# A change to a kernel

A Trainium2 kernel in raw Bass. Each change is traced through the code before it is run; then its result is given, and at the end why.

## The inputs

From the reference program:

~~~python
kernel_name = 'mk_xattn_ffn_d2_seqx_r4_b95a49'
~~~

The reference program's inputs, by name, type and shape:

~~~text
x: float32 [4, 512, 512]
ctx_512: float32 [4, 512, 128]
mask_SxS2_bk1: bool [512, 512]
mask_BxS2_bf0: bool [4, 512]
L0_xattn_Wq: float32 [128, 128]
L0_xattn_bq: float32 [128]
L0_xattn_Wk: float32 [128, 128]
L0_xattn_bk: float32 [128]
L0_ffn_w_gate: float32 [1408, 512]
L0_ffn_w_up: float32 [1408, 512]
L0_ffn_w_down: float32 [512, 1408]
L0_ffn_up_reorder_index: int32 [512]
L0_ffn_down_reorder_index: int32 [1408]
L1_xattn_Wq: float32 [2048, 512]
L1_xattn_w_kc_q: float32 [16, 128, 384]
L1_xattn_w_kc_kv: float32 [16, 128, 128]
L1_xattn_W_qr: float32 [16, 384, 64]
L1_xattn_W_kr: float32 [16, 128, 64]
L1_xattn_Wo: float32 [512, 2048]
L1_ffn_Wr: float32 [32, 512]
L1_ffn_U: float32 [32, 512, 16]
L1_ffn_V: float32 [32, 16, 512]
L1_ffn_attr: float32 [32, 32]
L1_ffn_Wa: float32 [1, 32]
~~~

## The kernel

This version passes the check below. Parts that the changes do not touch are left out, as marked.

~~~python
from contextlib import ExitStack
import numpy as np
import concourse.bass as bass
from concourse import mybir
P = 128
B, S, D = 4, 512, 512
T = B * S
NT = T // P
TPB = S // P
KC = D // P
DC = 128
FF = 1408
FC = FF // P
H = 16
HP = H // 2
R = 64
CQ = 384
QC = CQ // P
NP_ = B * HP
HALF = R
LN_EPS = 1e-5
# ... lines 22 to 35 left out
def ring(ctx, nc):
    def sb(name, shape, dt=F32):
        return ctx.enter_context(nc.sbuf_tensor(name, shape, dt))
    def ps(name, shape, dt=F32):
        return ctx.enter_context(nc.psum_tensor(name, shape, dt))
    def sem(name):
        return ctx.enter_context(nc.semaphore(name))
    return sb, ps, sem
# ... lines 44 to 49 left out
def after(eng, sem, value):
    if not isinstance(value, int) or value > 0:
        eng.wait_ge(sem, value)
# ... lines 53 to 58 left out
        sb, ps, _ = ring(ctx, nc)
# ... lines 60 to 67 left out
        stats = sb("a_stats", [P, NT, 6])
        mv = sb("a_mv", [P, NT, 2])
        var_eps = sb("a_vareps", [P, NT])
        m_half = sb("a_mhalf", [P, NT])
        qT = sb("a_qT", [P, S])
        kT = sb("a_kT", [P, B, S])
        neg_mean = sb("a_negmean", [P, NT])
        shift = sb("a_shift", [P, NT])
        unread = sb("a_unread", [P, D], BF16)
        xn = sb("a_xn", [P, 2, S])
        z = sb("a_z", [P, 2, S])
        prob = sb("a_prob", [P, 2, S])
# ... lines 80 to 83 left out
        ps_k = ps("a_psk", [P, 2, S])
        ps_s = ps("a_pss", [P, 2, S])
        ps_bias = ps("a_psbias", [P, 2, S])
        x_loaded = [sem(f"a_x_loaded{b}") for b in range(B)]
        w_loaded = sem("a_w_loaded")
        m_loaded = sem("a_m_loaded")
        halves = sem("a_halves")
        stats_done = sem("a_stats_done")
        rstd_done = sem("a_rstd_done")
# ... lines 93 to 104 left out
        x_done = sem("a_x_done")
# ... lines 106 to 110 left out
        block = ctx.enter_context(nc.Block())
        @block.sync
        def _(sp):
            sp.dma_start(wT[:, 0, :], d["L0_WqT"]).then_inc(w_loaded, 16)
            sp.dma_start(wT[:, 1, :], d["L0_WkT"]).then_inc(w_loaded, 16)
            sp.dma_start(bias_qk[:, 0:1], d["L0_xattn_bq"].rearrange("(p o) -> p o", o=1)).then_inc(w_loaded, 16)
            sp.dma_start(bias_qk[:, 1:2], d["L0_xattn_bk"].rearrange("(p o) -> p o", o=1)).then_inc(w_loaded, 16)
            sp.dma_start(ctxT[:], d["ctxT"]).then_inc(w_loaded, 16)
            x_rows = d["x"].rearrange("(n p) c -> p n c", p=P)
            for b in range(B):
                sp.dma_start(x_res[:, TPB * b:TPB * (b + 1), :], x_rows[:, TPB * b:TPB * (b + 1), :]).then_inc(x_loaded[b], 16)
                if b == 0:
                    sp.dma_start(mask8[:], d["attn_mask"].rearrange("(t p) l -> p t l", p=P)).then_inc(m_loaded, 16)
                    sp.dma_start(pad8[:], d["pad_mask"].rearrange("(o b) l -> o b l", o=1).broadcast_to([P, B, S])).then_inc(m_loaded, 16)
            sp.dma_start(w_in["idx"][:], d["down_idx"].rearrange("(c p) -> p c", p=P), allow_slow_non_contiguous=True).then_inc(w_in["idx_loaded"], 16)
            sp.dma_start(w_in["raw_d"][:], d["L0_ffn_w_down"].rearrange("(c p) k -> p c k", p=P)).then_inc(w_in["down_loaded"], 16)
            clear_stale(sp)
# ... lines 128 to 144 left out
                pool.tensor_scalar(tok["neg_mean"][:, tiles], tok["sum"][:, tiles], -1.0 / D, 0.0, ALU.mult, ALU.add).then_inc(tok_means, 1)
# ... lines 146 to 265 left out
SLOTS = 4
SCALES_SLOT = (2 * FC + 9) % SLOTS
def stage_quantize(nc, sem, clear_stale, d, scr, x_res, rstd, tok, w_guT, w_dT, scale_rows, ident_b, qT, out_scale, w_in):
    N = 2 * FC
    with ExitStack() as ctx:
        sb, ps, _ = ring(ctx, nc)
# ... lines 272 to 280 left out
        neg_mean, tok_sq = tok["neg_mean"], tok["sq"]
        unread = sb("w_unread", [P, D], BF16)
        var_eps = sb("w_vareps", [P, NT])
        m_half = sb("w_mhalf", [P, NT])
# ... lines 285 to 287 left out
        ps_t = ps("w_pst", [P, SLOTS, 1024], BF16)
# ... lines 289 to 299 left out
        halves = sem("w_halves")
        squared = sem("w_squared")
        var_done = sem("w_var_done")
        rstd_done = sem("w_rstd_done")
# ... lines 304 to 308 left out
        rows_loaded = sem("w_rows_loaded")
# ... lines 310 to 334 left out
        TOPS = ((0, 2), (2, 7), (7, 14), (14, N))
# ... lines 336 to 366 left out
        block = ctx.enter_context(nc.Block())
# ... lines 368 to 410 left out
        def _(pool):
            pool.memset(m_half[:], -0.5).then_inc(halves, 1)
            pool.memset(identf[:], 0.0).then_inc(ids, 1)
            pool.memset(ident_b[:], 0.0).then_inc(ids, 1)
            pool.wait_ge(ids, 2)
            for m in (identf, ident_b):
                pool.affine_select(out=m[:], in_=m[:], compare_op=ALU.not_equal, fill=1.0, base=0,
                                   pattern=[[-1, P]], channel_multiplier=1).then_inc(ids, 1)
            for n in range(NT):
                pool.wait_ge(scaled, n + 1)
                pool.tensor_scalar(raw[:, n, :], x_res[:, n, :], neg_mean[:, n:n + 1], 1.0, ALU.add, ALU.mult).then_inc(centred, 1)
            pool.wait_ge(halves, 1)
            pool.wait_ge(var_done, 1)
            pool.tensor_tensor(rstd[:], var_eps[:], m_half[:], ALU.pow).then_inc(rstd_done, 1)
# ... lines 425 to 515 left out
        def _(dve):
# ... lines 517 to 570 left out
            for o in range(ALL + 3):
# ... lines 572 to 587 left out
                    shift_item(o)
                if 0 < o <= ALL:
                    round_item(o - 1)
# ... lines 591 to 597 stand in the diff
        up = sb("g_up", [P, 2, FF])
        big = sb("g_big", [P, 2, FF], BF16)
        hq = sb("g_hq", [P, 2, FF], BF16)
        hqT = sb("g_hqT", [P, 2, FC, P], BF16)
# ... lines 602 to 604 left out
        ps_g = ps("g_psg", [P, 3, 512])
        ps_u = ps("g_psu", [P, 3, 512])
        ps_t = ps("g_pst", [P, 1024], BF16)
# ... lines 608 to 624 left out
        x_done = sem("g_x_done")
        CH = ((0, 512), (512, 1024), (1024, FF))
        TURNS = ((0, 8), (8, FC))
# ... lines 628 to 632 left out
            return 0 <= n < NT
        block = ctx.enter_context(nc.Block())
        @block.sync
# ... lines 636 to 645 stand in the diff
                if runs(n - 1):
                    m = n - 1
                    if runs(n - 3):
                        pool.wait_ge(hrounded, n - 2)
                    pool.wait_ge(silu_done, m + 1)
                    pool.wait_ge(up_out, m + 1)
                    pool.tensor_tensor(gate[:, m % 3, :], gate[:, m % 3, :], up[:, m % 2, :], ALU.mult).then_inc(prod_done, 1)
                if runs(n - 4):
                    m = n - 4
                    pool.wait_ge(y_out, m + 1)
                    pool.tensor_tensor(x_res[:, m, :], x_res[:, m, :], y[:, m % 2, :], ALU.add).then_inc(x_done, 1)
            steps(step)
# ... lines 658 to 718 left out
        def _(dve):
            def step(n):
# ... lines 721 to 741 left out
                if runs(n - 1):
# ... lines 743 to 750 left out
                    dve.tensor_scalar(htop[:, m % 3, 3:4], htop[:, m % 3, 2:3], ROUNDER, None, ALU.mult).then_inc(htops, 1)
            steps(step)
            dve.wait_ge(x_done, NT)
def weight_buffers(sb, sem):
    return {
        "idx": sb("w_idx", [P, FC], I32),
        "raw": sb("w_raw", [P, 2 * FC, D]),
        "raw_d": sb("w_rawd", [P, KC, FF]),
        "idx_loaded": sem("w_idx_loaded"),
        "gathered": sem("w_gathered"),
        "down_loaded": sem("w_down_loaded"),
    }
def scratch(nc, name, shape):
    return nc.dram_tensor(name, shape, F32).ap()
def one(a, n):
# ... lines 766 to 928 stand in the diff
        kv = sb("l_kv", [P, 2, TPB, DC], F32R)
        q_st = sb("l_qst", [P, 2, 2, S], F32R)
        k_pair = sb("l_kpair", [P, 2, S], F32R)
        k_st = sb("l_kst", [P, 2, 2, 2, S], F32R)
# ... lines 933 to 942 stand in the diff
        m_half = sb("l_mhalf", [P, 1])
        x_rstd = sb("l_xrstd", [P, 1])
        nmax = sb("l_nmax", [P, 4])
        rsum = sb("l_rsum", [P, 4])
        rinv = sb("l_rinv", [P, 4])
        ps_s = ps("l_pss", [P, 2, S])
        ps_p = ps("l_psp", [P, 2, S])
        ps_qk = ps("l_psqk", [P, S])
        ps_c = ps("l_psc", [P, 2, S])
        ps_o = ps("l_pso", [P, D])
        w_loaded = [sem(f"l_w_loaded{s}") for s in range(2)]
        xT_loaded = [sem(f"l_xT_loaded{c}") for c in range(KC)]
        kvT_loaded = sem("l_kvT_loaded")
        kv_loaded = [sem(f"l_kv_loaded{c}") for c in range(TPB)]
        pv_mm = sem("l_pv_mm")
        out_loaded = [sem(f"l_out_loaded{s}") for s in range(2)]
        x_loaded = [sem(f"l_x_loaded{s}") for s in range(2)]
        x_stats = sem("l_x_stats")
        half_made = sem("l_half_made")
        rstd_done = sem("l_rstd_done")
        x_normed = sem("l_x_normed")
        x_turned = sem("l_x_turned")
        x_hi = sem("l_x_hi")
# ... lines 966 to 971 stand in the diff
        k_mm = sem("l_k_mm")
        q_hi = sem("l_q_hi")
        q_lo = sem("l_q_lo")
# ... lines 975 to 981 left out
        normed = sem("l_normed")
# ... lines 983 to 989 left out
        def flat(a):
            letters = "bcdefg"[:len(a.shape) - 1]
            return a.rearrange(f"p {' '.join(letters)} -> p ({' '.join(letters)})").bitcast(F32)
# ... lines 993 to 1003 left out
        def lagged(n, j, lag):
            at = j - lag
            if isinstance(n, int) and n == 0 and at < 0:
                return None
            if at >= UNITS:
                return None
            return at
        def next_pair(n, j):
# ... lines 1012 to 1017 stand in the diff
            return 2 * n + j // 8, j % 8
        def turned_next(n, j):
            if j % UNITS == 8:
# ... lines 1021 to 1026 left out
        def out_step(n, j):
            at = j - OUT_LAG
# ... lines 1029 to 1034 left out
        block = ctx.enter_context(nc.Block())
        @block.sync
        def _(sp):
            def load_pair(slot, h):
                sp.dma_start(flat(a_w[:, slot]), one(scr["a"], h)).then_inc(w_loaded[slot], 16)
                sp.dma_start(flat(kr_w[:, slot]), one(scr["kr"], h)).then_inc(w_loaded[slot], 16)
            def load_values(b, c):
                sp.dma_start(kv[:, :, c, :].bitcast(F32), one(scr["kv"], b).rearrange("p (a t c) -> p a t c", a=2, t=TPB)[:, :, c, :]).then_inc(kv_loaded[c], 16)
# ... lines 1043 to 1053 left out
            def load_tokens(b):
                for c in range(KC):
                    sp.dma_start(flat(xT[:, c]), one(scr["xT"], b)[:, c * 2 * S:(c + 1) * 2 * S]).then_inc(xT_loaded[c], 16)
            xT_tiles = scr["xT"].rearrange("b p (c a t n) -> b t p c a n", c=KC, a=2, t=TPB)
            def load_next(b, t):
                if not isinstance(b, int) or b or t >= 2:
                    sp.wait_ge(x_normed, TPB * b + t - 1)
                sp.dma_start(x_raw[:, t % 2, :], one(x2, b + 1)[t]).then_inc(x_loaded[t % 2], 16)
            def store_next(b, t):
                sp.wait_ge(x_lo, TPB * b + t + 1)
                sp.dma_start(one(xT_tiles, b + 1)[t].rearrange("p c a n -> p (c a) n"), xT_next[:].rearrange("p c a n -> p (c a) n").bitcast(F32)).then_inc(x_stored, 16)
            def load_keys(b):
# ... lines 1066 to 1080 stand in the diff
                    if not (first and p == 0):
                        move_keys(g, p % 2)
                    if p == HP - 1 and not last:
                        sp.wait_ge(k_mm, HP * (b + 1))
                        load_keys(b + 1)
                    if not (last and p >= HP - 2):
                        sp.wait_ge(q_mm, g + 1)
                        load_pair(p % 2, (p + 2) % HP)
# ... lines 1089 to 1120 left out
            for t in range(TPB):
                sp.wait_ge(added, (4 * B - 1) * TPB + t + 1)
                sp.dma_start(x3[B - 1, t], acc[:, t, :]).then_inc(acc_stored[t], 16)
            for t in range(TPB):
                sp.wait_ge(acc_stored[t], 16 * B)
            clear_stale(sp)
        @block.gpsimd
        def _(pool):
            def unit(n, j):
                if j < UNITS:
                    pool.wait_ge(rinv_done, UNITS * n + j + 1)
                    pool.tensor_tensor(prob[:, j % 4, :], prob[:, j % 4, :], rinv[:, j % 4:j % 4 + 1].broadcast_to([P, S]), ALU.mult).then_inc(normed, 1)
                k, i = ahead(n, j)
                if i == 2:
# ... lines 1135 to 1141 stand in the diff
            def keys(p, slot):
                after(pe, q_lo, 2 * p)
                pe.wait_ge(w_loaded[slot], 32 * (p // 2 + 1))
                pe.wait_ge(kvT_loaded, 16 * (p // HP + 1))
                for m, (x, y) in enumerate(((0, 0), (0, 1), (1, 0))):
                    ins = pe.matmul(ps_qk[:], kr_w[:, slot, x, :], kvT[:, y, :], start=(m == 0), stop=(m == 2))
                ins.then_inc(k_mm, 1)
            def queries(p, slot, c):
                if c == 0:
                    pe.wait_ge(k_lo, p + 1)
                pe.wait_ge(xT_loaded[c], 16 * (p // HP + 1))
                for m, (x, y) in enumerate(((0, 0), (0, 1), (1, 0))):
                    ins = pe.matmul(ps_qk[:], a_w[:, slot, x, c, :], xT[:, c, y, :], start=(c == 0 and m == 0), stop=(c == KC - 1 and m == 2))
                if c == KC - 1:
                    ins.then_inc(q_mm, 1)
            def unit(n, j):
                u = UNITS * n + j
                if j < UNITS:
# ... lines 1160 to 1166 left out
                    for x in range(2):
                        ins = pe.matmul(ps_s[:, j % 2, :], q_st[:, pair % 2, h, t * P:(t + 1) * P], k_st[:, pair % 2, h, x, :],
# ... lines 1169 to 1189 left out
                if (at := out_step(n, j)) is not None:
# ... lines 1191 to 1198 left out
                    for k, x, y in products[4 * (step - 1):4 * step] if step else ():
                        slot = (QUAD * quad + k) % HEADS
                        ins = pe.matmul(ps_o[:], cT[:, slot, x, t * P:(t + 1) * P], out_w[:, quad % 2, k, y, :], start=((k, x, y) == products[0]), stop=((k, x, y) == products[-1]))
# ... lines 1202 to 1207 left out
                if i == 6:
                    pe.wait_ge(x_normed, k + 1)
                    pe.wait_ge(q_lo, 2 * (4 * n + j // 8 + 1) + 2)
                    for c in range(KC):
                        ins = pe.transpose(ps_qk[:, c * P:(c + 1) * P], xn[:, c * P:(c + 1) * P], ident[:])
                    ins.then_inc(x_turned, 1)
                if j % 8 == 0 and next_pair(n, j) is not None and not (isinstance(n, int) and n == 0 and j == 0):
                    if (done := turned_next(n, j)) is not None:
                        pe.wait_ge(x_lo, done)
                    keys(*next_pair(n, j))
            def prepare(p, slot, i):
                if i == 2:
                    queries(p, slot, 0)
# ... lines 1221 to 1230 stand in the diff
            def keep_queries(p, slot):
                act.wait_ge(q_mm, p + 1)
                after(act, s_mm, 8 * (p - 1))
                for h in range(2):
                    rows = slice(h * R, (h + 1) * R)
                    act.activation(q_st[rows, slot, h, :], ps_qk[rows, :], ACT.Copy).then_inc(q_hi, 1)
            def keep_keys(p, slot):
                act.wait_ge(k_mm, p + 1)
                if not isinstance(p, int) or p >= 1:
                    act.wait_ge(k_moved[1 - slot], 64 * ((p - 1) // 2 + 1))
                act.activation(k_pair[:, 0, :], ps_qk[:], ACT.Copy).then_inc(k_hi, 1)
            def prepare(p, slot, i):
                if i == 1:
                    keep_keys(p, slot)
                if i == 4:
                    keep_queries(p, slot)
            def unit(n, j):
                u = UNITS * n + j
                if (at := lagged(n, j, TURN_LAG)) is not None:
                    act.wait_ge(turned, u - TURN_LAG + 1)
                    g = HEADS * n + at // 4
                    if at % 4 == 0:
                        after(act, pv_mm, TPB * (g - 1))
                    act.activation(pT[:, (at // 4) % 2, 0, :, (at % 4) * P:(at % 4 + 1) * P],
                                   ps_p[:, at % 2, :].rearrange("p (c n) -> p c n", n=P), ACT.Copy).then_inc(pT_hi, 1)
                if j < UNITS:
                    act.wait_ge(max_done, u + 1)
                    after(act, turned, u - 3)
                    act.activation(prob[:, j % 4, :], ps_s[:, j % 2, :], ACT.Exp, bias=nmax[:, j % 4:j % 4 + 1],
                                   accum_out=rsum[:, j % 4:j % 4 + 1]).then_inc(exp_done, 1)
# ... lines 1261 to 1266 stand in the diff
                    prepare(np[0], np[1], j % 8)
                k, i = ahead(n, j)
                if i == 7:
# ... lines 1270 to 1277 stand in the diff
            def keep_queries(p, slot):
                for h in range(2):
                    rows, other = slice(h * R, (h + 1) * R), slice((1 - h) * R, (2 - h) * R)
                    dve.wait_ge(q_hi, 2 * p + h + 1)
                    dve.tensor_tensor(q_st[other, slot, h, :], ps_qk[rows, :], q_st[rows, slot, h, :].bitcast(F32), ALU.subtract).then_inc(q_lo, 1)
            def keep_keys(p):
                dve.wait_ge(k_hi, p + 1)
                dve.tensor_tensor(k_pair[:, 1, :], ps_qk[:], k_pair[:, 0, :].bitcast(F32), ALU.subtract).then_inc(k_lo, 1)
            def prepare(p, slot, i):
                if i == 1:
                    keep_keys(p)
                if i == 4:
                    keep_queries(p, slot)
# ... lines 1291 to 1293 left out
            def unit(n, j):
# ... lines 1295 to 1311 left out
                if j % 4 == 3 and (at := out_step(n, j - 1)) is not None:
# ... lines 1313 to 1316 left out
                    dve.wait_ge(added, TPB * q_index + t) if not isinstance(n, int) or n or quad or t else None
                    dve.tensor_tensor(acc[:, t, :], ps_o[:], acc[:, t, :], ALU.add).then_inc(added, 1)
                if (np := next_pair(n, j)) is not None:
                    prepare(np[0], np[1], j % 8)
                if i == 1:
                    dve.wait_ge(x_loaded[j // 8], 16 * (n + 1))
                    dve.bn_stats(stats[:], x_raw[:, j // 8, :]).then_inc(x_stats, 1)
                    past(dve, x_stats, 3 * k + 1, ticks)
                    dve.bn_aggr(mv[:], stats[:]).then_inc(x_stats, 1)
                    dve.wait_ge(x_stats, 3 * k + 2)
                    dve.tensor_scalar(var_eps[:], mv[:, 1:2], LN_EPS, None, ALU.add).then_inc(x_stats, 1)
                if i == 7:
                    dve.wait_ge(x_hi, k + 1)
                    dve.tensor_tensor(xT_next[:, :, 1, :], ps_qk[:].rearrange("p (c n) -> p c n", n=P), xT_next[:, :, 0, :].bitcast(F32), ALU.subtract).then_inc(x_lo, 1)
                if i == 3:
# ... lines 1332 to 1340 stand in the diff
TOP = 2
def stage_routed_experts(nc, sem, clear_stale, d, x_in, out, ident):
    with ExitStack() as ctx:
        sb, ps, _ = ring(ctx, nc)
# ... lines 1345 to 1356 left out
        xn = sb("e_xn", [P, D])
        stats = sb("e_stats", [P, 2, 6])
        mv = sb("e_mv", [P, 2, 2])
        var_eps = sb("e_vareps", [P, 2])
        rstd = sb("e_rstd", [P, 2])
        xT = sb("e_xT", [P, 2, KC, 2, P], F32R)
# ... lines 1363 to 1373 left out
        ps_t = ps("e_pst", [P, 2, D])
        ps_s = ps("e_pss", [P, 2, D])
        ps_h = ps("e_psh", [P, 2, E * RE])
        ps_v = ps("e_psv", [P, 2, D])
        w_loaded = [sem(f"e_w_loaded{i}") for i in range(3)]
        a_loaded = sem("e_a_loaded")
        x_loaded = [sem(f"e_x_loaded{b}") for b in range(B)]
# ... lines 1381 to 1385 left out
        stats_done = sem("e_stats_done")
        rstd_done = sem("e_rstd_done")
        normed = sem("e_normed")
        x_turned = sem("e_x_turned")
# ... lines 1390 to 1415 left out
        block = ctx.enter_context(nc.Block())
# ... lines 1417 to 1440 left out
        def _(pool):
            pool.iota(order[:], pattern=[[1, E]], base=0, channel_multiplier=0, allow_small_or_imprecise_dtypes=True).then_inc(setup, 1)
            pool.memset(eps[:], -0.5).then_inc(setup, 1)
            pool.wait_ge(setup, 2)
            def invert_std(n, s):
                pool.wait_ge(stats_done, 3 * (n + 1))
                pool.tensor_tensor(rstd[:, s:s + 1], var_eps[:, s:s + 1], eps[:, 0:1], ALU.pow).then_inc(rstd_done, 1)
            for n in range(2):
                invert_std(n, n)
            def step(n, s):
                if runs(n, 2):
                    invert_std(n + 2, s)
            steps(pool, step)
# ... lines 1454 to 1642 left out
    sin, cos = np.repeat(np.sin(angle), 2, axis=-1), np.repeat(np.cos(angle), 2, axis=-1)
# ... lines 1644 to 1654 left out
class Stages:
# ... lines 1656 to 1658 left out
    def sem(self, name):
        self.shared.append(self.lasting.enter_context(self.nc.semaphore(name)))
        return self.shared[-1]
    def run(self, build, *args):
        before, stale = self.held, self.used
        self.held, self.used = ExitStack(), []
        def sem(name):
            self.used.append(self.held.enter_context(self.nc.semaphore(name)))
            return self.used[-1]
        build(self.nc, sem, lambda sp: clear(sp, stale), *args)
        before.close()
# ... lines 1670 to 1672 left out
            def _(sp):
                clear(sp, self.used + self.shared)
        self.held.close()
        self.lasting.close()
def program(nc, d, out):
    stages = Stages(nc)
    with ExitStack() as ctx:
        sb, _, _ = ring(ctx, nc)
        ident = sb("ident", [P, P])
        scr = {
            "x2": scratch(nc, "s_x2", [T, D]),
            "x3": scratch(nc, "s_x3", [T, D]),
            "kv": scratch(nc, "s_kv", [B, P, 2 * TPB * DC]),
            "kvT": scratch(nc, "s_kvT", [B, P, 2 * S]),
            "a": scratch(nc, "s_a", [HP, P, 2 * KC * P]),
            "kr": scratch(nc, "s_kr", [HP, P, 2 * P]),
# ... lines 1689 to 1720 stand in the diff
    def rows_by_chunks(a):
        return a.reshape(H, QC, P, -1).transpose(0, 2, 1, 3).reshape(H, P, -1)
    parts = {
# ... lines 1724 to 1734 left out
def kernel(**inputs):
# ... lines 1736 to 1740 left out
    cos, sin = latent_tables()
# ... lines 1742 to 1772 left out
~~~

## The check

Each version is built for the chip and then run in the instruction-level simulator with its race detector on. The run must end, and the outputs must be finite and agree with the reference within bounds. A version can fail by a data race, a semaphore race, a deadlock, NaN or inf, wrong values, a read of memory that it has not written, or a refusal by the build. The simulator fills memory that was never written with NaN and refuses most reads of bytes that still belong to an earlier tile. The race detector takes semaphore waits and drains, with what follows from them, as order. Queue order serves between TensorE's matmuls and transposes, except in the row-tile case below; on another engine it does not order a compute instruction's write after an earlier compute instruction's read, whatever the distance. It also counts as data races, when nothing orders them, two engines on one PSUM bank and 32-partition quadrant, reads included; two matmuls from different row tiles of one tiling mode into one bank and quadrant; and two Pool instructions in which different Q7 cores both read or both write the same 16 partitions, the cores being counted from each operand's start partition. A wait on an engine's compute instruction covers its earlier compute instructions. Most reads of SBUF or PSUM bytes last written under another tensor's name are refused, padding included.

## Change 1, to the kernel above

~~~diff
--- before.py
+++ after.py
@@ -591,7 +591,7 @@
                 heads(o)
             dve.wait_ge(tok_scales, 4)
             dve.wait_ge(rounded, ALL)
-def stage_quantized_gated(nc, sem, clear_stale, d, x_res, w_guT, w_dT, scale_rows, ident_b, qT, out_scale, x_out, x_stored, load_next):
+def stage_quantized_gated(nc, sem, clear_stale, d, x_res, w_guT, w_dT, scale_rows, ident_b, qT, out_scale, x_out, x_stored, load_next, hand_over):
     with ExitStack() as ctx:
         sb, ps, _ = ring(ctx, nc)
         gate = sb("g_gate", [P, 3, FF])
@@ -636,10 +636,16 @@
         def _(sp):
             load_next(sp)
             x_rows = x_out.rearrange("(n p) c -> p n c", p=P)
-            for b in range(B):
+            for b in range(B - 1):
                 sp.wait_ge(x_done, TPB * (b + 1))
                 sp.dma_start(x_rows[:, TPB * b:TPB * (b + 1), :], x_res[:, TPB * b:TPB * (b + 1), :]).then_inc(x_stored, 16)
+                if b == 0:
+                    hand_over(sp)
             clear_stale(sp)
+            for n in range(NT - TPB, NT):
+                sp.wait_ge(x_done, n + 1)
+                sp.dma_start(x_rows[:, n, :], x_res[:, n, :]).then_inc(x_stored, 16)
+            sp.wait_ge(x_stored, 16 * (B - 1 + TPB))
         @block.gpsimd
         def _(pool):
             def step(n):
@@ -766,163 +772,37 @@
     names = "bcdefg"[:len(a.shape) - 1]
     spaced = " ".join(names)
     return a[bass.ds(n, 1)].rearrange(f"a {spaced} -> (a {names[0]}) {spaced[2:]}") if not isinstance(n, int) else a[n]
-def head_buffers(sb, sem):
+def latent_buffers(sb, sem):
     return {
-        "kv": sb("p_kv", [P, NT, DC]),
-        "cos": sb("p_cos", [P, TPB, DC]),
-        "sin": sb("p_sin", [P, TPB, DC]),
-        "kv_loaded": sem("p_kv_loaded"),
-        "x_stored": sem("p_x_stored"),
+        "kv_rows": sb("l_kvrows", [P, NT, DC]),
+        "cos": sb("l_cos", [P, TPB, DC]),
+        "sin": sb("l_sin", [P, TPB, DC]),
+        "kr_raw": sb("l_krraw", [P, HP, P]),
+        "a_w": sb("l_aw", [P, 2, 2, KC, P], F32R),
+        "acc": sb("l_acc", [P, TPB, D]),
+        "rows_loaded": sem("l_rows_loaded"),
+        "kr_loaded": sem("l_kr_loaded"),
+        "a_loaded": sem("l_a_loaded"),
+        "x_loaded": sem("l_first_x_loaded"),
+        "x_stored": sem("l_x2_stored"),
     }
-def load_heads(sp, d, h_in):
-    sp.dma_start(h_in["kv"][:], d["ctx"].rearrange("(n p) c -> p n c", p=P)).then_inc(h_in["kv_loaded"], 16)
-    sp.dma_start(h_in["cos"][:], d["rope_cos"].rearrange("(n p) c -> p n c", p=P)).then_inc(h_in["kv_loaded"], 16)
-    sp.dma_start(h_in["sin"][:], d["rope_sin"].rearrange("(n p) c -> p n c", p=P)).then_inc(h_in["kv_loaded"], 16)
-def stage_prepare(nc, sem, clear_stale, d, scr, x_res, mean, rstd, ident, h_in):
-    with ExitStack() as ctx:
-        sb, ps, _ = ring(ctx, nc)
-        kv, cos, sin, kv_loaded = h_in["kv"], h_in["cos"], h_in["sin"], h_in["kv_loaded"]
-        rot = sb("p_rot", [P, TPB, DC])
-        kvs = sb("p_kvs", [P, 2, 2, TPB, DC], F32R)
-        kvTs = sb("p_kvTs", [P, 2, 2, S], F32R)
-        kr_raw = sb("p_krraw", [P, HP, P])
-        kr = sb("p_kr", [P, HP, 2, P], F32R)
-        xn = sb("p_xn", [P, 2, D])
-        xT = sb("p_xT", [P, 4, KC, 2, P], F32R)
-        stats = sb("p_stats", [P, NT, 6])
-        mv = sb("p_mv", [P, NT, 2])
-        var_eps = sb("p_vareps", [P, NT])
-        m_half = sb("p_mhalf", [P, NT])
-        ps_t = ps("p_pst", [P, 2, 512])
-        ps_k = ps("p_psk", [P, 2, 512])
-        rope_done = sem("p_rope_done")
-        kv_hi = sem("p_kv_hi")
-        kv_lo = sem("p_kv_lo")
-        kv_turned = sem("p_kv_turned")
-        kvT_hi = sem("p_kvT_hi")
-        kvT_lo = sem("p_kvT_lo")
-        kv_stored = [sem(f"p_kv_stored{s}") for s in range(2)]
-        kvT_stored = [sem(f"p_kvT_stored{s}") for s in range(2)]
-        kr_loaded = sem("p_kr_loaded")
-        kr_hi = sem("p_kr_hi")
-        kr_lo = sem("p_kr_lo")
-        kr_stored = sem("p_kr_stored")
-        halves = sem("p_halves")
-        stats_done = sem("p_stats_done")
-        rstd_done = sem("p_rstd_done")
-        normed = sem("p_normed")
-        x_turned = sem("p_x_turned")
-        x_hi = sem("p_x_hi")
-        x_lo = sem("p_x_lo")
-        xT_stored = sem("p_xT_stored")
-        block = ctx.enter_context(nc.Block())
-        @block.sync
-        def _(sp):
-            xT_dram = scr["xT"].rearrange("b p (c a t n) -> b t p c a n", c=KC, a=2, t=TPB)
-            sp.dma_start(kr_raw[:], d["kr_pairs"].rearrange("h p n -> p h n")).then_inc(kr_loaded, 16)
-            for n in range(TPB):
-                sp.wait_ge(x_lo, n + 1)
-                sp.dma_start(xT_dram[0][n].rearrange("p c a n -> p (c a) n"),
-                             xT[:, n].rearrange("p c a n -> p (c a) n").bitcast(F32)).then_inc(xT_stored, 16)
-                if n == 1:
-                    sp.wait_ge(kr_lo, 1)
-                    sp.dma_start(scr["kr"].rearrange("h p n -> p h n"), kr[:].rearrange("p h a n -> p h (a n)").bitcast(F32)).then_inc(kr_stored, 16)
-            for b in range(B):
-                sp.wait_ge(kv_lo, b + 1)
-                sp.dma_start(scr["kv"][b], kvs[:, b % 2].rearrange("p a t c -> p (a t c)").bitcast(F32)).then_inc(kv_stored[b % 2], 16)
-                sp.wait_ge(kvT_lo, b + 1)
-                sp.dma_start(scr["kvT"][b], kvTs[:, b % 2].rearrange("p a l -> p (a l)").bitcast(F32)).then_inc(kvT_stored[b % 2], 16)
-            clear_stale(sp)
-            sp.wait_ge(h_in["x_stored"], 16 * B)
-            sp.wait_ge(kr_stored, 16)
-            sp.wait_ge(xT_stored, 16 * TPB)
-            for s in range(2):
-                sp.wait_ge(kv_stored[s], 16 * B // 2)
-                sp.wait_ge(kvT_stored[s], 16 * B // 2)
-        @block.gpsimd
-        def _(pool):
-            pool.memset(m_half[:], -0.5).then_inc(halves, 1)
-            pool.wait_ge(halves, 1)
-            pool.wait_ge(stats_done, 2 * TPB + 2)
-            pool.tensor_tensor(rstd[:, :TPB], var_eps[:, :TPB], m_half[:, :TPB], ALU.pow).then_inc(rstd_done, 1)
-            pool.wait_ge(kv_loaded, 48)
-            for b in range(B):
-                rows = kv[:, TPB * b:TPB * (b + 1), :]
-                after(pool, rope_done, 4 * b)
-                pool.tensor_tensor(rot[:, :, :DC // 2], rows[:, :, DC // 2:], sin[:, :, :DC // 2], ALU.mult).then_inc(rope_done, 1)
-                pool.tensor_tensor(rot[:, :, DC // 2:], rows[:, :, :DC // 2], sin[:, :, DC // 2:], ALU.mult).then_inc(rope_done, 1)
-                pool.wait_ge(rope_done, 4 * b + 2)
-                pool.tensor_tensor(rows, rows, cos[:], ALU.mult).then_inc(rope_done, 1)
-                pool.wait_ge(rope_done, 4 * b + 3)
-                pool.tensor_tensor(rows, rows, rot[:], ALU.add).then_inc(rope_done, 1)
-        @block.tensor
-        def _(pe):
-            for n in range(TPB):
-                pe.wait_ge(normed, n + 1)
-                after(pe, x_lo, n - 1)
-                for c in range(KC):
-                    ins = pe.transpose(ps_t[:, n % 2, c * P:(c + 1) * P], xn[:, n % 2, c * P:(c + 1) * P], ident[:])
-                ins.then_inc(x_turned, 1)
-            for b in range(B):
-                pe.wait_ge(rope_done, 4 * b + 4)
-                after(pe, kvT_lo, b - 1)
-                for t in range(TPB):
-                    ins = pe.transpose(ps_k[:, b % 2, t * P:(t + 1) * P], kv[:, TPB * b + t, :], ident[:])
-                ins.then_inc(kv_turned, 1)
-        @block.scalar
-        def _(act):
-            for n in range(TPB):
-                act.wait_ge(x_turned, n + 1)
-                act.activation(xT[:, n, :, 0, :], ps_t[:, n % 2, :].rearrange("p (c n) -> p c n", n=P), ACT.Copy).then_inc(x_hi, 1)
-                if n == 0:
-                    act.wait_ge(kr_loaded, 16)
-                    act.activation(kr[:, :, 0, :], kr_raw[:], ACT.Copy).then_inc(kr_hi, 1)
-            for b in range(B):
-                s = b % 2
-                act.wait_ge(rope_done, 4 * b + 4)
-                after(act, kv_stored[s], 16 * (b // 2))
-                act.activation(kvs[:, s, 0], kv[:, TPB * b:TPB * (b + 1), :], ACT.Copy).then_inc(kv_hi, 1)
-                act.wait_ge(kv_turned, b + 1)
-                after(act, kvT_stored[s], 16 * (b // 2))
-                act.activation(kvTs[:, s, 0, :], ps_k[:, s, :], ACT.Copy).then_inc(kvT_hi, 1)
-        @block.vector
-        def _(dve):
-            for n in range(TPB):
-                dve.bn_stats(stats[:, n, :], x_res[:, n, :]).then_inc(stats_done, 1)
-            for n in range(TPB):
-                dve.wait_ge(stats_done, n + 1)
-                dve.bn_aggr(mv[:, n, :], stats[:, n, :]).then_inc(stats_done, 1)
-            dve.wait_ge(stats_done, 2 * TPB)
-            dve.tensor_scalar(var_eps[:, :TPB], mv[:, :TPB, 1], LN_EPS, None, ALU.add).then_inc(stats_done, 1)
-            dve.tensor_copy(mean[:, :TPB], mv[:, :TPB, 0]).then_inc(stats_done, 1)
-            dve.wait_ge(rstd_done, 1)
-            dve.wait_ge(stats_done, 2 * TPB + 2)
-            for n in range(TPB + 1):
-                if n < TPB:
-                    after(dve, x_turned, n - 1)
-                    dve.tensor_scalar(xn[:, n % 2, :], x_res[:, n, :], mean[:, n:n + 1], rstd[:, n:n + 1], ALU.subtract, ALU.mult).then_inc(normed, 1)
-                if n >= 1:
-                    m = n - 1
-                    dve.wait_ge(x_hi, m + 1)
-                    dve.tensor_tensor(xT[:, m, :, 1, :], ps_t[:, m % 2, :].rearrange("p (c n) -> p c n", n=P),
-                                      xT[:, m, :, 0, :].bitcast(F32), ALU.subtract).then_inc(x_lo, 1)
-                if n == 1:
-                    dve.wait_ge(kr_hi, 1)
-                    dve.tensor_tensor(kr[:, :, 1, :], kr_raw[:], kr[:, :, 0, :].bitcast(F32), ALU.subtract).then_inc(kr_lo, 1)
-            for b in range(B):
-                s = b % 2
-                dve.wait_ge(kv_hi, b + 1)
-                dve.tensor_tensor(kvs[:, s, 1], kv[:, TPB * b:TPB * (b + 1), :], kvs[:, s, 0].bitcast(F32), ALU.subtract).then_inc(kv_lo, 1)
-                dve.wait_ge(kvT_hi, b + 1)
-                dve.tensor_tensor(kvTs[:, s, 1, :], ps_k[:, s, :], kvTs[:, s, 0, :].bitcast(F32), ALU.subtract).then_inc(kvT_lo, 1)
-def stage_latent_attention(nc, sem, clear_stale, d, scr, x_out, ident):
+def load_latent(sp, d, scr, l_in):
+    sp.dma_start(l_in["kv_rows"][:], d["ctx"].rearrange("(n p) c -> p n c", p=P)).then_inc(l_in["rows_loaded"], 16)
+    sp.dma_start(l_in["cos"][:], d["rope_cos"].rearrange("(n p) c -> p n c", p=P)).then_inc(l_in["rows_loaded"], 16)
+    sp.dma_start(l_in["sin"][:], d["rope_sin"].rearrange("(n p) c -> p n c", p=P)).then_inc(l_in["rows_loaded"], 16)
+    sp.dma_start(l_in["kr_raw"][:], d["kr_pairs"].rearrange("h p n -> p h n")).then_inc(l_in["kr_loaded"], 16)
+    for h in range(2):
+        sp.dma_start(l_in["a_w"][:, h].rearrange("p a c n -> p (a c n)").bitcast(F32), scr["a"][h]).then_inc(l_in["a_loaded"], 16)
+def stage_latent_attention(nc, sem, clear_stale, d, scr, x_out, ident, l_in):
     UNITS, HEADS, ITERS = 32, 8, B * H // 8
     TURN_LAG, PV_LAG, OUT_LAG = 2, 6, 23
     QUAD = 4
     with ExitStack() as ctx:
         sb, ps, _ = ring(ctx, nc)
         out_w = sb("l_outw", [P, 2, QUAD, 2, D], F32R)
-        a_w = sb("l_aw", [P, 2, 2, KC, P], F32R)
+        a_w, acc, kv_rows, kr_raw = l_in["a_w"], l_in["acc"], l_in["kv_rows"], l_in["kr_raw"]
+        cos, sin = l_in["cos"], l_in["sin"]
+        rot = sb("l_rot", [P, TPB, DC])
         kr_w = sb("l_krw", [P, 2, 2, P], F32R)
         xT = sb("l_xT", [P, KC, 2, S], F32R)
         kvT = sb("l_kvT", [P, 2, S], F32R)
@@ -933,10 +813,14 @@
         prob = sb("l_prob", [P, 4, S])
         pT = sb("l_pT", [P, 2, 2, TPB, S], F32R)
         cT = sb("l_cT", [P, HEADS, 2, S], F32R)
-        acc = sb("l_acc", [P, TPB, D])
         x_raw = sb("l_xraw", [P, 2, D])
         xn = sb("l_xn", [P, D])
         xT_next = sb("l_xTnext", [P, KC, 2, P], F32R)
+        first_stats = sb("l_firststats", [P, TPB, 6])
+        first_mv = sb("l_firstmv", [P, TPB, 2])
+        first_var = sb("l_firstvar", [P, TPB])
+        first_rstd = sb("l_firstrstd", [P, TPB])
+        first_half = sb("l_firsthalf", [P, TPB])
         stats = sb("l_stats", [P, 6])
         mv = sb("l_mv", [P, 2])
         var_eps = sb("l_vareps", [P, 1])
@@ -966,6 +850,23 @@
         x_lo = sem("l_x_lo")
         x_stored = sem("l_x_stored")
         ticks = sem("l_ticks")
+        rope_done = sem("l_rope_done")
+        kr_hi = sem("l_kr_hi")
+        kr_lo = sem("l_kr_lo")
+        kr_stored = sem("l_kr_stored")
+        rows_hi = sem("l_rows_hi")
+        rows_lo = sem("l_rows_lo")
+        rows_turned = sem("l_rows_turned")
+        cols_hi = sem("l_cols_hi")
+        cols_lo = sem("l_cols_lo")
+        rows_stored = sem("l_rows_stored")
+        cols_stored = sem("l_cols_stored")
+        first_stats_done = sem("l_first_stats_done")
+        first_rstd_done = sem("l_first_rstd_done")
+        first_normed = sem("l_first_normed")
+        first_turned = sem("l_first_turned")
+        first_hi = sem("l_first_hi")
+        first_lo = sem("l_first_lo")
         acc_loaded = [sem(f"l_acc_loaded{t}") for t in range(TPB)]
         acc_stored = [sem(f"l_acc_stored{t}") for t in range(TPB)]
         q_mm = sem("l_q_mm")
@@ -1012,6 +913,12 @@
             if j >= UNITS or (isinstance(n, int) and n == ITERS - 1 and j >= UNITS - 8):
                 return None
             return n * 4 + j // 8 + 1, (j // 8 + 1) % 2
+        kr_parts = cT[:, 6:8].rearrange("p h a n -> p (h a n)").rearrange("p (h a n) -> p h a n", h=HP, a=2)
+        first_banks = [ps_s[:, 0, :], ps_s[:, 1, :], ps_p[:, 0, :], ps_p[:, 1, :]]
+        def rows_parts(b, part):
+            return kv[:, part] if b == 0 else cT[:, b - 1, part, :].rearrange("p (t c) -> p t c", t=TPB)
+        def cols_parts(b, part):
+            return kvT[:, part, :] if b == 0 else cT[:, 2 + b, part, :]
         def ahead(n, j):
             if j >= 2 * 8 or (isinstance(n, int) and n >= ITERS - 2):
                 return None, None
@@ -1066,15 +973,25 @@
                 sp.dma_start(flat(kvT), one(scr["kvT"], b)).then_inc(kvT_loaded, 16)
             x2 = scr["x2"].rearrange("(b t p) c -> b t p c", b=B, p=P)
             x3 = x_out.rearrange("(b t p) c -> b t p c", b=B, p=P)
-            load_keys(0)
-            load_pair(0, 0)
-            load_tokens(0)
-            load_pair(1, 1)
+            sp.sem_inc(kvT_loaded, 16)
+            for s in range(2):
+                sp.sem_inc(w_loaded[s], 32)
+            for c in range(TPB):
+                sp.sem_inc(kv_loaded[c], 16)
+                sp.sem_inc(acc_loaded[c], 16)
+            for c in range(KC):
+                sp.sem_inc(xT_loaded[c], 16)
             move_keys(0, 0)
-            for c in range(TPB):
-                load_values(0, c)
-            for t in range(TPB):
-                sp.dma_start(acc[:, t, :], x2[0, t]).then_inc(acc_loaded[t], 16)
+            sp.wait_ge(kr_lo, 2)
+            sp.dma_start(scr["kr"].rearrange("h p n -> p h n"), kr_parts.rearrange("p h a n -> p h (a n)").bitcast(F32)).then_inc(kr_stored, 16)
+            for b in range(1, B):
+                sp.wait_ge(rows_lo, b + 1)
+                sp.dma_start(scr["kv"][b], flat(cT[:, b - 1])).then_inc(rows_stored, 16)
+                sp.wait_ge(cols_lo, b + 1)
+                sp.dma_start(scr["kvT"][b], flat(cT[:, 2 + b])).then_inc(cols_stored, 16)
+            sp.wait_ge(kr_stored, 16)
+            sp.wait_ge(rows_stored, 16 * (B - 1))
+            sp.wait_ge(cols_stored, 16 * (B - 1))
             def batch(b, first=False, last=False):
                 for p in range(HP):
                     g = HP * b + p
@@ -1135,7 +1052,21 @@
                     pool.wait_ge(x_stats, 3 * k + 3)
                     pool.tensor_tensor(x_rstd[:], var_eps[:], m_half[:], ALU.pow).then_inc(rstd_done, 1)
             pool.memset(m_half[:], -0.5).then_inc(half_made, 1)
-            pool.wait_ge(half_made, 1)
+            pool.memset(first_half[:], -0.5).then_inc(half_made, 1)
+            pool.wait_ge(half_made, 2)
+            pool.wait_ge(l_in["rows_loaded"], 48)
+            for b in range(B):
+                rows = kv_rows[:, TPB * b:TPB * (b + 1), :]
+                after(pool, rope_done, 4 * b)
+                pool.tensor_tensor(rot[:, :, :DC // 2], rows[:, :, DC // 2:], sin[:, :, :DC // 2], ALU.mult).then_inc(rope_done, 1)
+                pool.tensor_tensor(rot[:, :, DC // 2:], rows[:, :, :DC // 2], sin[:, :, DC // 2:], ALU.mult).then_inc(rope_done, 1)
+                if b == 0:
+                    pool.wait_ge(first_stats_done, 2 * TPB + 1)
+                    pool.tensor_tensor(first_rstd[:], first_var[:], first_half[:], ALU.pow).then_inc(first_rstd_done, 1)
+                pool.wait_ge(rope_done, 4 * b + 2)
+                pool.tensor_tensor(rows, rows, cos[:], ALU.mult).then_inc(rope_done, 1)
+                pool.wait_ge(rope_done, 4 * b + 3)
+                pool.tensor_tensor(rows, rows, rot[:], ALU.add).then_inc(rope_done, 1)
             iterations(pool, unit, 0)
         @block.tensor
         def _(pe):
@@ -1221,10 +1152,30 @@
                 elif i == 3:
                     for c in range(1, KC):
                         queries(p, slot, c)
+            def turn_rows(b):
+                pe.wait_ge(rope_done, 4 * b + 4)
+                after(pe, cols_lo, b - 1)
+                for t in range(TPB):
+                    ins = pe.transpose(ps_c[:, b % 2, t * P:(t + 1) * P], kv_rows[:, TPB * b + t, :], ident[:])
+                ins.then_inc(rows_turned, 1)
+            for t in range(TPB):
+                pe.wait_ge(first_normed, t + 1)
+                for c in range(KC):
+                    ins = pe.transpose(first_banks[t][:, c * P:(c + 1) * P], prob[:, t, c * P:(c + 1) * P], ident[:])
+                ins.then_inc(first_turned, 1)
+            turn_rows(0)
+            pe.wait_ge(kr_lo, 1)
+            pe.wait_ge(cols_lo, 1)
             keys(0, 0)
+            turn_rows(1)
+            pe.wait_ge(l_in["a_loaded"], 32)
+            pe.wait_ge(first_lo, TPB)
             for i in range(8):
                 prepare(0, 0, i)
             keys(1, 1)
+            for b in range(2, B):
+                turn_rows(b)
+            pe.wait_ge(rows_lo, 1)
             iterations(pe, unit, OUT_LAG)
         @block.scalar
         def _(act):
@@ -1261,6 +1212,10 @@
                 if j % 4 == 2 and (at := lagged(n, j, PV_LAG + 4)) is not None:
                     g = HEADS * n + at // 4
                     act.wait_ge(pv_mm, TPB * (g + 1))
+                    if isinstance(n, int) and n == 0 and at // 4 == 0:
+                        act.wait_ge(kr_stored, 16)
+                        act.wait_ge(rows_stored, 16 * (B - 1))
+                        act.wait_ge(cols_stored, 16 * (B - 1))
                     after(act, out_mm, TPB * (UNITS // 16 * n + at // 16))
                     act.activation(cT[:, (at // 4) % HEADS, 0, :], ps_c[:, (at // 4) % 2, :], ACT.Copy).then_inc(c_hi, 1)
                 if (np := next_pair(n, j)) is not None:
@@ -1270,8 +1225,27 @@
                     act.wait_ge(x_turned, k + 1)
                     after(act, x_stored, 16 * k)
                     act.activation(xT_next[:, :, 0, :], ps_qk[:].rearrange("p (c n) -> p c n", n=P), ACT.Copy).then_inc(x_hi, 1)
-            for i in range(8):
-                prepare(0, 0, i)
+            def split_rows(b):
+                act.wait_ge(rope_done, 4 * b + 4)
+                act.activation(rows_parts(b, 0), kv_rows[:, TPB * b:TPB * (b + 1), :], ACT.Copy).then_inc(rows_hi, 1)
+            def split_cols(b):
+                act.wait_ge(rows_turned, b + 1)
+                act.activation(cols_parts(b, 0), ps_c[:, b % 2, :], ACT.Copy).then_inc(cols_hi, 1)
+            act.wait_ge(l_in["kr_loaded"], 16)
+            act.activation(kr_w[:, :, 0, :], kr_raw[:, :2, :], ACT.Copy).then_inc(kr_hi, 1)
+            act.activation(kr_parts[:, :, 0, :], kr_raw[:], ACT.Copy).then_inc(kr_hi, 1)
+            for t in range(TPB):
+                act.wait_ge(first_turned, t + 1)
+                act.activation(xT[:, :, 0, t * P:(t + 1) * P], first_banks[t].rearrange("p (c n) -> p c n", n=P), ACT.Copy).then_inc(first_hi, 1)
+            split_cols(0)
+            split_rows(0)
+            prepare(0, 0, 1)
+            split_rows(1)
+            split_cols(1)
+            prepare(0, 0, 4)
+            for b in range(2, B):
+                split_rows(b)
+                split_cols(b)
             iterations(act, unit, PV_LAG + 5)
         @block.vector
         def _(dve):
@@ -1332,9 +1306,41 @@
                     dve.wait_ge(rstd_done, k + 1)
                     after(dve, x_turned, k)
                     dve.tensor_scalar(xn[:], x_raw[:, j // 8, :], mv[:, 0:1], x_rstd[:], ALU.subtract, ALU.mult).then_inc(x_normed, 1)
+            def split_rows(b):
+                dve.wait_ge(rows_hi, b + 1)
+                dve.tensor_tensor(rows_parts(b, 1), kv_rows[:, TPB * b:TPB * (b + 1), :], rows_parts(b, 0).bitcast(F32), ALU.subtract).then_inc(rows_lo, 1)
+            def split_cols(b):
+                dve.wait_ge(cols_hi, b + 1)
+                dve.tensor_tensor(cols_parts(b, 1), ps_c[:, b % 2, :], cols_parts(b, 0).bitcast(F32), ALU.subtract).then_inc(cols_lo, 1)
             dve.sem_inc(out_mm, TPB)
-            for i in range(8):
-                prepare(0, 0, i)
+            dve.wait_ge(l_in["x_loaded"], 16)
+            for t in range(TPB):
+                dve.bn_stats(first_stats[:, t, :], acc[:, t, :]).then_inc(first_stats_done, 1)
+            for t in range(TPB):
+                dve.wait_ge(first_stats_done, t + 1)
+                dve.bn_aggr(first_mv[:, t, :], first_stats[:, t, :]).then_inc(first_stats_done, 1)
+            dve.wait_ge(first_stats_done, 2 * TPB)
+            dve.tensor_scalar(first_var[:], first_mv[:, :, 1], LN_EPS, None, ALU.add).then_inc(first_stats_done, 1)
+            dve.wait_ge(kr_hi, 1)
+            dve.tensor_tensor(kr_w[:, :, 1, :], kr_raw[:, :2, :], kr_w[:, :, 0, :].bitcast(F32), ALU.subtract).then_inc(kr_lo, 1)
+            dve.wait_ge(first_rstd_done, 1)
+            for t in range(TPB):
+                dve.tensor_scalar(prob[:, t, :], acc[:, t, :], first_mv[:, t, 0:1], first_rstd[:, t:t + 1], ALU.subtract, ALU.mult).then_inc(first_normed, 1)
+            for t in range(TPB):
+                dve.wait_ge(first_hi, t + 1)
+                dve.tensor_tensor(xT[:, :, 1, t * P:(t + 1) * P], first_banks[t].rearrange("p (c n) -> p c n", n=P),
+                                  xT[:, :, 0, t * P:(t + 1) * P].bitcast(F32), ALU.subtract).then_inc(first_lo, 1)
+            split_cols(0)
+            split_rows(0)
+            prepare(0, 0, 1)
+            split_rows(1)
+            split_cols(1)
+            prepare(0, 0, 4)
+            dve.wait_ge(kr_hi, 2)
+            dve.tensor_tensor(kr_parts[:, :, 1, :], kr_raw[:], kr_parts[:, :, 0, :].bitcast(F32), ALU.subtract).then_inc(kr_lo, 1)
+            for b in range(2, B):
+                split_rows(b)
+                split_cols(b)
             iterations(dve, unit, OUT_LAG + 1)
 E = 32
 RE = 16
@@ -1689,32 +1695,31 @@
             "b": scratch(nc, "s_b", [H, P, 2 * D]),
             "xT": scratch(nc, "s_xT", [B, P, 2 * KC * S]),
         }
-        if True:
+        with ExitStack() as late:
             with ExitStack() as first:
-                sb1, _, _ = ring(first, nc)
-                tok = {"sum": sb1("tok_sum", [P, NT]), "neg_mean": sb1("tok_negmean", [P, NT]), "sq": sb1("tok_sq", [P, NT])}
-                x_res = sb1("x_res", [P, NT, D])
-                mean = sb1("mean", [P, NT])
-                rstd = sb1("rstd", [P, NT])
-                with ExitStack() as gated:
-                    def far(name, shape, dt=F32):
-                        return gated.enter_context(nc.sbuf_tensor(name, shape, dt, side="right"))
-                    with ExitStack() as loads:
-                        sb_in, _, _ = ring(loads, nc)
-                        w_in = weight_buffers(sb_in, stages.sem)
-                        stages.run(stage_masked_attention, d, x_res, mean, rstd, ident, tok, w_in)
-                        w_guT = far("w_guT", [P, KC, 2 * FF], BF16)
-                        w_dT = far("w_dT", [P, FC, D], BF16)
-                        scale_rows = far("scale_rows", [P, 2 * FF + D])
-                        ident_b = far("ident_b", [P, P], BF16)
-                        qT = far("tokens_qT", [P, NT, KC, P], BF16)
-                        out_scale = far("out_scale", [P, NT])
-                        stages.run(stage_quantize, d, scr, x_res, rstd, tok, w_guT, w_dT, scale_rows, ident_b, qT, out_scale, w_in)
-                    h_in = head_buffers(sb1, stages.sem)
-                    stages.run(stage_quantized_gated, d, x_res, w_guT, w_dT, scale_rows, ident_b, qT, out_scale,
-                          scr["x2"], h_in["x_stored"], lambda sp: load_heads(sp, d, h_in))
-                stages.run(stage_prepare, d, scr, x_res, mean, rstd, ident, h_in)
-            stages.run(stage_latent_attention, d, scr, scr["x3"], ident)
+                def far(name, shape, dt=F32):
+                    return first.enter_context(nc.sbuf_tensor(name, shape, dt, side="right"))
+                tok = {"sum": far("tok_sum", [P, NT]), "neg_mean": far("tok_negmean", [P, NT]), "sq": far("tok_sq", [P, NT])}
+                x_res = far("x_res", [P, NT, D])
+                mean = far("mean", [P, NT])
+                rstd = far("rstd", [P, NT])
+                with ExitStack() as loads:
+                    sb_in, _, _ = ring(loads, nc)
+                    w_in = weight_buffers(sb_in, stages.sem)
+                    stages.run(stage_masked_attention, d, x_res, mean, rstd, ident, tok, w_in)
+                    w_guT = far("w_guT", [P, KC, 2 * FF], BF16)
+                    w_dT = far("w_dT", [P, FC, D], BF16)
+                    scale_rows = far("scale_rows", [P, 2 * FF + D])
+                    ident_b = far("ident_b", [P, P], BF16)
+                    qT = far("tokens_qT", [P, NT, KC, P], BF16)
+                    out_scale = far("out_scale", [P, NT])
+                    stages.run(stage_quantize, d, scr, x_res, rstd, tok, w_guT, w_dT, scale_rows, ident_b, qT, out_scale, w_in)
+                sb_late, _, _ = ring(late, nc)
+                l_in = latent_buffers(sb_late, stages.sem)
+                stages.run(stage_quantized_gated, d, x_res, w_guT, w_dT, scale_rows, ident_b, qT, out_scale,
+                           scr["x2"], l_in["x_stored"], lambda sp: load_latent(sp, d, scr, l_in),
+                           lambda sp: sp.dma_start(l_in["acc"][:], x_res[:, :TPB, :]).then_inc(l_in["x_loaded"], 16))
+            stages.run(stage_latent_attention, d, scr, scr["x3"], ident, l_in)
         stages.run(stage_routed_experts, d, scr["x3"], out, ident)
     stages.end()
 def head_weights(inputs):
~~~

### Trace

1. Hunks in order.
 - Gated signature: adds `hand_over`.
 - Gated sync: batch stores for b=0..2, `hand_over(sp)` after b=0, `clear_stale`, four single-tile stores, then a wait for `16 * (B - 1 + TPB)`.
 - `head_buffers`/`stage_prepare` are removed. `latent_buffers` and `load_latent` add `kv_rows`, `cos`, `sin`, `kr_raw`, `a_w`, `acc` and five shared semaphores.
 - Latent stage: `rot`, `first_*` tiles, 17 semaphores, views `kr_parts` (cT slots 6-7), `first_banks`, `rows_parts`, `cols_parts`.
 - Latent sync: `sem_inc` replaces the first loads; the kr, kv and kvT stores are added.
 - - Pool, PE, ACT, DVE: the preparation work moves before `iterations`; ACT gains waits before its first cT write in `iterations`.
 - Program: `x_res`, `tok`, `mean`, `rstd` move to the right side; `hand_over` copies `x_res[:, :TPB, :]` to `acc`.

2. Gated sync. b=0,1,2 wait `x_done` 4, 8, 12; n=12..15 wait 13..16. Stores: 3+4=7, and 7·16=112 matches the final wait. Nobody waits on an intermediate count. The early `clear_stale` clears the quantize stage's semaphores, not `x_stored`, which comes from `stages.sem`. The hand-over reads tiles 0-3 after `x_done` ≥ 4, and Pool has finished writing them. Counts hold.

3. Is `scr["a"]` written before `load_latent` reads it in the gated stage? The removed `stage_prepare` stores only xT, kr, kv and kvT. `stage_quantize` takes `scr` and precedes this point; its store lines are left out.

4. Space in the latent stage, bytes per partition. `ident` 512. `l_in`: 8192+2048+2048+4096+8192+8192=32768, giving 33280. `out_w` 32768 → 66048; `rot` 2048 → 68096; `kr_w` 2048 → 70144; `xT` 16384 → 86528; `kvT` 4096 → 90624; `kv` 4096 → 94720; `q_st` 8192 → 102912; `k_pair` 4096 → 107008; `k_st` 16384 → 123392; `prob` 8192 → 131584; `pT` 32768 → 164352; `cT` 32768 → 197120; `x_raw` 4096, `xn` 2048, `xT_next` 4096 → 207360. The small tiles add 96+32+16+16+16+24+8+4+4+4+16+16+16=268, so 207628. About 208 KiB (212992) is usable; it fits. PSUM: 2+2+1+2+1=8 banks.

5. The hand-over DMA is not waited in the gated stage. Can latent writes land on `x_res` while it still reads? With 212992 as the top, `x_res` begins at 212992−192−32768=180032, and tiles 0-3 end at 188224. cT slots 3, 4, 5 cover 176640..188928; slot 6 begins at 188928. ACT's early `kr_parts` write waits only `kr_loaded`, but starts 704 bytes above tile 3. Slots 3-5 are `cols_parts(1..3)`: ACT waits `rows_turned` ≥ 2, PE got there through `first_normed`, and DVE through `dve.wait_ge(l_in["x_loaded"], 16)`. Pool's memsets near 207400 lie in tile 13, whose store is waited. Closed under that layout; the allocator's exact top is unprinted.

6. Right-side lifetimes: `first` closes before the latent stage, while `late` holds `l_in` until after it. `loads` closes before `latent_buffers` is allocated, so the left stack unwinds in order.

7. Pool. The memsets bring `half_made` to 2, waited. For b=0 two products into `rot`, then `first_stats_done` ≥ 9 (4+4+1), then pow; `rope_done` 2 guards the in-place cos product, 3 the add. b=3 ends at 16. `after(pool, rope_done, 4 * b)` guards reuse of `rot`. Pool operands are all SBUF.

8. DVE start. bn_stats ×4, bn_aggr with waits 1..4, wait 8, `first_var`; then `kr_hi` 1 and `first_rstd_done` 1. ACT raises `kr_hi` from `kr_loaded` alone, and Pool needs only `rows_loaded` and the statistics. No cycle. DVE's `first_mv` reads are ordered by DVE's own wait at 8.

9. Transposes: `prob[:, t]` waits `first_normed` t+1; `first_banks` are four distinct banks. ACT reads bank t after `first_turned` t+1, DVE after `first_hi` t+1. PE waits `first_lo` 4 before queries and hence before any score write. Is DVE's later `acc` write ordered after its own early reads of `acc`? Its `first_normed` feeds PE, and the output add depends on PE results, so a cross-engine chain orders the pair.

10. Bank `ps_c`: turns 0, 1 take banks 0, 1; turn 2 waits `cols_lo` 1, turn 3 waits 2. The first PV matmul reads `pT`, whose parts ACT and DVE make only after their last `split_cols`; waits on those cover both engines' reads of both banks. PE's exact PV waits are left out.

11. Deadlock walk. PE: turns, `turn_rows(0)`, `kr_lo` 1, `cols_lo` 1, `keys(0,0)`, `turn_rows(1)`, `a_loaded` 32, `first_lo` 4, queries, `keys(1,1)` on `q_lo` 2, turns 2 and 3, `rows_lo` 1. ACT and DVE each run cols 0, rows 0, keys, rows 1, cols 1, queries, then (DVE) the kr split, then b=2,3. Every `cols_hi` needs only a turn PE issued earlier. ACT's q_hi lets DVE raise `q_lo` 2, which frees `keys(1,1)`. SP waits `k_lo` in effect, `kr_lo` 2, `rows_lo` and `cols_lo` 2..4; none depends on SP's later loads. It closes.

12. Semaphores raised by `sp.sem_inc`: `w_loaded[s]` 32, `kvT_loaded` 16, others 16, replacing exactly the old loads. The next DMA on `w_loaded[0]` comes after `q_mm` ≥ 1, so the first wait at 32 has one source. The real data orders are `kr_lo` 1, `cols_lo` 1, `a_loaded` 32, `first_lo` 4 and `rows_lo` 1, all in PE's program before use, and for `acc` DVE's `dve.wait_ge(l_in["x_loaded"], 16)`. `kr_w` slot 0 is overwritten by `load_pair` only after `q_mm` 1, and `kr_stored` is waited before that read of `scr["kr"]`.

13. cT reuse. `kr_parts`: 2·2·512=2048 elements equals 8·2·128. kv stores use slots 0,1,2, kvT stores 3,4,5; `flat` gives 1024 columns, matching `2 * TPB * DC` and `2 * S`. Stores await both parts. ACT's first cT write in `iterations` is n=0, j=10, at=0, exactly the guarded case, waiting 16, 48, 48. DVE's low part follows `c_hi`. Later slots inherit the order.

14. Layout: `xT[:, :, part, t*P...]` takes p c n as before; `kv[:, part]` is [P, 4, 128]; `acc` holds x2's first batch. Values are the same as through DRAM. All four preloading semaphores plus `x_stored` are waited before the final clear.

15. Weighing. No certain fault appears. The riskiest access is ACT's `kr_parts` write beside the hand-over's read of `x_res` tiles 0-3: 704 bytes separate them under the 208 KiB layout, while cT slots 3-5 are closed by `dve.wait_ge(l_in["x_loaded"], 16)`. The forecast is a pass.

Verdict before the run: it passes the check (chance of passing: 80 in 100).

### Result

The version passed the check. It also gave the right result on a Trainium2 chip.

## Why change 1 passed

A near version read memory that it had not written, or went out of bounds:

~~~text
RuntimeError: Attempt to read data for sbuf tensor x_res (id: 10) accessed memory that's potentially conflicting with
  - l_firststats (line 38, 
~~~

From that version to this one:

~~~diff
--- before.py
+++ after.py
@@ -637,5 +637,5 @@
             load_next(sp)
             x_rows = x_out.rearrange("(n p) c -> p n c", p=P)
-            for b in range(B):
+            for b in range(B - 1):
                 sp.wait_ge(x_done, TPB * (b + 1))
                 sp.dma_start(x_rows[:, TPB * b:TPB * (b + 1), :], x_res[:, TPB * b:TPB * (b + 1), :]).then_inc(x_stored, 16)
@@ -643,4 +643,8 @@
                     hand_over(sp)
             clear_stale(sp)
+            for n in range(NT - TPB, NT):
+                sp.wait_ge(x_done, n + 1)
+                sp.dma_start(x_rows[:, n, :], x_res[:, n, :]).then_inc(x_stored, 16)
+            sp.wait_ge(x_stored, 16 * (B - 1 + TPB))
         @block.gpsimd
         def _(pool):
~~~

The easiest place to break is the end of `stage_quantized_gated`. `x_res` is released before the latent stage, whose left-side tiles grow into its bytes. By the trace's sum, `first_stats` ("l_firststats") starts at 207360, inside tile 13 if the usable top is 212992. In the latent stage DVE writes it after only `dve.wait_ge(l_in["x_loaded"], 16)`, which covers the hand-over of tiles 0 to 3 and says nothing about the stores of later tiles.

The line that holds is `sp.wait_ge(x_stored, 16 * (B - 1 + TPB))`: 3 batch stores and 4 single-tile stores, 7 · 16 = 112. The Trainium skill's DMA page says that only the full completion count means all data has landed. So every store has read `x_res` before the stage ends.

The near version issued four batch stores, then `clear_stale(sp)`, with no such wait. The wait that used to cover them, `sp.wait_ge(h_in["x_stored"], 16 * B)`, stood in the removed `stage_prepare`. The message names a read of `x_res` that conflicts with `l_firststats`; likely this is the last batch store (tiles 12 to 15) meeting DVE's `bn_stats` write. The split into single-tile stores alone would not order this; a version with the split but without the wait is not run.

The trace in hindsight. The forecast was right. Steps 2 and 5 decided it: step 2 recounted 7 · 16 = 112, and step 5 placed Pool's memsets, which write small tiles beside `first_stats`, "in tile 13, whose store is waited". With `x_res` at 180032, tile 13 spans 206656 to 208704, and the near version's conflict with `l_firststats` fits that layout. 

Step 15 chose another access as the riskiest, the `kr_parts` write 704 bytes above tile 3; the near run points to the final store wait instead. The allocator's exact top was a guess in steps 4 and 5; the pass shows that the tiles fit, not the exact addresses. Steps 3 and 10 rested on left-out lines, and the pass shows no fault there. The given chip result was also right.

To carry over. When a stage that ended with a wait on a DMA's completion is removed and a buffer's release moves earlier, check that every DMA still reading that buffer is waited in full before the next stage's tiles can take its bytes.
